# A change to a kernel

A Trainium2 kernel in raw Bass. Each change is traced through the code before it is run; then its result is given, and at the end why.

## The reference

~~~python
import numpy as np
import jax
import jax.numpy as jnp
def _softmax(x, axis=-1):
    return jax.nn.softmax(x, axis=axis)
def _gelu(x):
    return jax.nn.gelu(x, approximate=True)
def _silu(x):
    return jax.nn.silu(x)
def _sigmoid(x):
    return jax.nn.sigmoid(x)
def _layernorm(x, axis=-1, eps=1e-05):
    m = jnp.mean(x, axis=axis, keepdims=True)
    v = jnp.var(x, axis=axis, keepdims=True)
    return (x - m) / jnp.sqrt(v + eps)
def _scatter_add(tgt, idx, src, axis=0):
    return tgt.at[idx].add(src)
def _segment_sum(src, seg, n):
    return jax.ops.segment_sum(src, seg, n)
kernel_name = 'mk_adaln_d1_jaxref_r4_6c6e47'
def setup_inputs(seed: int=0):
    np.random.seed(seed)
    _w = jnp.asarray
    def _L0_attn_setup():
        import jax, jax.numpy as jnp
        import numpy as np
        D_MODEL = 256
        N_HEADS = 16
        HEAD_DIM = D_MODEL // N_HEADS
        NEG_INF = jnp.float32(-1e+30)
        def _alibi_causal_mask(S, dtype):
            q = jnp.arange(S)[:, None]
            k = jnp.arange(S)[None, :]
            return jnp.where(k <= q, -(q - k).astype(dtype), NEG_INF)
        key = jax.random.key(seed)
        ks = jax.random.split(key, 5)
        B, S, D = (4, 512, D_MODEL)
        scale = 1.0 / np.sqrt(D)
        x = jax.random.normal(ks[0], (B, S, D), dtype=jnp.float32)
        w_qkv = jax.random.normal(ks[1], (3 * D, D), dtype=jnp.float32) * scale
        b_qkv = jnp.zeros((3 * D,), dtype=jnp.float32)
        w_out = jax.random.normal(ks[2], (D, D), dtype=jnp.float32) * scale
        b_out = jnp.zeros((D,), dtype=jnp.float32)
        return {'x': x, 'w_qkv': w_qkv, 'b_qkv': b_qkv, 'w_out': w_out, 'b_out': b_out}
    _L0_attn_in = _L0_attn_setup()
    def _L0_ffn_setup():
        import jax, jax.numpy as jnp
        import numpy as np
        TOP_P = 0.3
        key = jax.random.key(seed)
        k1, k2, k3, k4 = jax.random.split(key, 4)
        B, S, D, H, E = (4, 1024, 256, 256, 8)
        x = jax.random.normal(k1, (B, S, D), dtype=jnp.float32)
        gate_W = jax.random.normal(k2, (E, D), dtype=jnp.float32) / np.float32(np.sqrt(D))
        expert_W = jax.random.normal(k3, (E, H, D), dtype=jnp.float32) / np.float32(np.sqrt(D))
        out_W = jax.random.normal(k4, (D, H), dtype=jnp.float32) / np.float32(np.sqrt(H))
        return {'x': x, 'gate_W': gate_W, 'expert_W': expert_W, 'out_W': out_W}
    _L0_ffn_in = _L0_ffn_setup()
    _L0_c = _w((lambda *s: np.random.randn(*s).astype(np.float32) * 0.05)(32, 256))
    _L0_wmod = _w((lambda *s: np.random.randn(*s).astype(np.float32) * 0.05)(256, 6 * 256) * 256 ** (-0.5))
    _d = {'L0_attn_x': _L0_attn_in['x'], 'L0_attn_w_qkv': _L0_attn_in['w_qkv'], 'L0_attn_b_qkv': _L0_attn_in['b_qkv'], 'L0_attn_w_out': _L0_attn_in['w_out'], 'L0_attn_b_out': _L0_attn_in['b_out'], 'L0_ffn_gate_W': _L0_ffn_in['gate_W'], 'L0_ffn_expert_W': _L0_ffn_in['expert_W'], 'L0_ffn_out_W': _L0_ffn_in['out_W'], 'L0_c': _L0_c, 'L0_wmod': _L0_wmod}
    _x0 = _d['L0_attn_x']
    _d['L0_attn_x'] = jax.random.normal(jax.random.fold_in(jax.random.key(seed), 1), (32, 512, 256), dtype=_x0.dtype)
    del _x0
    return _d
def reference(L0_attn_x, L0_attn_w_qkv, L0_attn_b_qkv, L0_attn_w_out, L0_attn_b_out, L0_ffn_gate_W, L0_ffn_expert_W, L0_ffn_out_W, L0_c, L0_wmod):
    def _L0_attn_ref(x, w_qkv, b_qkv, w_out, b_out):
        import jax, jax.numpy as jnp
        import numpy as np
        D_MODEL = 256
        N_HEADS = 16
        HEAD_DIM = D_MODEL // N_HEADS
        NEG_INF = jnp.float32(-1e+30)
        def _alibi_causal_mask(S, dtype):
            q = jnp.arange(S)[:, None]
            k = jnp.arange(S)[None, :]
            return jnp.where(k <= q, -(q - k).astype(dtype), NEG_INF)
        B, S, D = x.shape
        H, hd = (N_HEADS, HEAD_DIM)
        qkv = x @ w_qkv.T + b_qkv
        q, k, v = jnp.split(qkv, 3, axis=-1)
        q = q.reshape(B, S, H, hd).transpose(0, 2, 1, 3)
        k = k.reshape(B, S, H, hd).transpose(0, 2, 1, 3)
        v = v.reshape(B, S, H, hd).transpose(0, 2, 1, 3)
        scores = jnp.einsum('bhqd,bhkd->bhqk', q, k) / np.sqrt(hd)
        scores = scores + _alibi_causal_mask(S, scores.dtype)
        probs = jax.nn.softmax(scores, axis=-1)
        out = jnp.einsum('bhqk,bhkd->bhqd', probs, v)
        out = out.transpose(0, 2, 1, 3).reshape(B, S, D)
        return out @ w_out.T + b_out
    def _L0_ffn_ref(x, gate_W, expert_W, out_W):
        import jax, jax.numpy as jnp
        import numpy as np
        TOP_P = 0.3
        B, S, D = x.shape
        E = gate_W.shape[0]
        N = B * S
        p = jax.nn.softmax(jnp.einsum('bsd,ed->bse', x, gate_W), axis=-1).reshape(N, E)
        tpi = (p > TOP_P).astype(jnp.int32)
        cnt = jnp.sum(tpi[:, :, None] == jnp.arange(E)[None, None, :], axis=1)
        scale = cnt.astype(x.dtype) * p
        x2 = x.reshape(N, D)
        h = jnp.einsum('nd,ehd->neh', x2, expert_W)
        final = jnp.einsum('neh,ne->nh', h, scale)
        out = jnp.einsum('nh,dh->nd', final, out_W).reshape(B, S, D)
        return out
    x = L0_attn_x
    mod = (_silu(L0_c) @ L0_wmod).reshape(L0_c.shape[0], 6, 1, -1)
    sa, ca, ga, sb, cb, gb = (mod[:, 0], mod[:, 1], mod[:, 2], mod[:, 3], mod[:, 4], mod[:, 5])
    ga = (2 * (ga >= 0) - 1) * jnp.maximum(jnp.abs(ga), 0.25)
    gb = (2 * (gb >= 0) - 1) * jnp.maximum(jnp.abs(gb), 0.25)
    h = _layernorm(x, axis=-1) * (1 + ca) + sa
    x = x + ga * _L0_attn_ref(h, L0_attn_w_qkv, L0_attn_b_qkv, L0_attn_w_out, L0_attn_b_out)
    h = _layernorm(x, axis=-1) * (1 + cb) + sb
    x = x + gb * _L0_ffn_ref(h, L0_ffn_gate_W, L0_ffn_expert_W, L0_ffn_out_W)
    return x
_drawn_inputs = setup_inputs
def setup_inputs(seed=0):
    import zlib
    import numpy as np
    out = dict(_drawn_inputs(seed))
    spreads = {'L0_attn_b_qkv': (0.0, 0.294), 'L0_attn_b_out': (0.0, 0.32)}
    factors = {}
    for name, (base, spread) in spreads.items():
        noise = np.random.default_rng([zlib.crc32(name.encode()), seed]).standard_normal(out[name].shape)
        drawn = base * np.exp(spread * noise) if base else spread * noise
        out[name] = jnp.asarray(drawn.astype(out[name].dtype))
    for name, factor in factors.items():
        out[name] = (out[name] * factor).astype(out[name].dtype)
    return out
~~~

## The kernel

This version passes the check below. Parts that the changes do not touch are left out, as marked.

~~~python
from contextlib import ExitStack
import numpy as np
import concourse.bass as bass
from concourse import mybir
F32 = mybir.dt.float32
F16 = mybir.dt.float16
BF16 = mybir.dt.bfloat16
ALU = mybir.AluOpType
ACT = mybir.ActivationFunctionType
AX = mybir.AxisListType
P = 128
WS = 16.0
FS = 4 * WS * WS
QONE = 64.0
EPS = 1e-5
TOP_P = 0.3
SLOTS = 16
LOADS = 14
TURNED_AT, ROWS_AT, SET_DVE = 16, 24, 32
SET_PE = 2
STACK_DMAS = 10
def build(nc, x, w_qkv, b_qkv, w_out, b_out, gate_w, expert_w, out_w, cond, wmod,
          ident_d, mask_kq_d, mask_qk_d, kaug_d, out):
    NB, S, D = x.shape
    H, HD = 16, 16
    QT = S // P
    DC = D // P
    E = gate_w.shape[0]
    HP = H // 2
    assert (S, D, QT, DC) == (512, 256, 4, 2) and E == 8
    ctx = ExitStack()
    with ctx:
        def sb(name, shape, dt):
            return ctx.enter_context(nc.sbuf_tensor(name, shape, dt))
        def sem(name):
            return ctx.enter_context(nc.semaphore(name))
        def dram(name, shape, dt):
            return nc.dram_tensor(name, shape, dt, kind="Internal").ap()
        ps = ctx.enter_context(nc.psum_tensor("ps", [P, 8, 512], F32))
        ST, MX, PVB, MISC = 0, 3, 5, 6
        ident = sb("ident", [P, P], F32)
        identb = sb("identb", [P, P], BF16)
        mask_kq = sb("mask_kq", [P, P], BF16)
        mask_qk = sb("mask_qk", [P, P], BF16)
        wqkv_hi = sb("wqkv_hi", [P, DC, 3 * D], F16)
        wqkv_lo = sb("wqkv_lo", [P, DC, 3 * D], F16)
# ... lines 47 to 52 left out
        bqk = sb("bqk", [P, 4], F32)
        bv = sb("bv", [P, DC], F32)
        modT = sb("modT", [P, NB, 8], F32)
        zrow = sb("zrow", [2, 4 * S], F16)
        qs = sb("qs", [P, HP, S], F16)
        kz = sb("kz", [P, H, S], F16)
        prob = sb("prob", [P, 8, 10 * P], F32)
        va = sb("va", [P, QT, H, 32], F32)
# ... lines 61 to 63 left out
        xa = sb("xa", [P, QT, D], F32)
        xn_a = sb("xn_a", [P, QT, D], F32)
# ... lines 66 to 68 left out
        ve_a = sb("ve_a", [P, QT], F32)
        nm_a = sb("nm_a", [P, QT], F32)
        rs_a = sb("rs_a", [P, QT], F32)
# ... lines 72 to 88 left out
        x1 = sb("x1", [P, QT, D], F32)
        xn_c = sb("xn_c", [P, QT, D], F32)
# ... lines 91 to 93 left out
        ve_c = sb("ve_c", [P, QT], F32)
        nm_c = sb("nm_c", [P, QT], F32)
        rs_c = sb("rs_c", [P, QT], F32)
# ... lines 97 to 116 left out
        def lend(rows, *dims):
            size = int(np.prod(dims))
            got = spare[0:rows, taken[0]:taken[0] + size]
            taken[0] += size
            if len(dims) == 2:
                got = got.rearrange("p (a b) -> p a b", a=dims[0])
            if len(dims) == 3:
                got = got.rearrange("p (a b c) -> p a b c", a=dims[0], b=dims[1])
            return got
        wq_nat, wo_nat, ow_nat = lend(P, 6, D), lend(P, DC, D), lend(P, DC, D)
        ex_nat, g_nat, c_nat = lend(P, 2, DC, D), lend(E, D), lend(NB, D)
        wm_nat, b_raw, bo_bc = lend(P, DC, 6 * D), lend(P, 4), lend(NB, D)
        c_exp, c_silu, c_silu_t = lend(NB, D), lend(NB, D), lend(P, DC, NB)
        g_sgn, g_abs, mrow = lend(NB, 2 * D), lend(NB, 2 * D), lend(NB, 3 * D)
        ow_t = vst[:, 0:2, :]
        qk_d = dram("qk_d", [2, 2, 2, P, S], F16)
        negm_d = dram("negm_d", [4, 16, P], F16)
        ou_d = dram("ou_d", [4 * P, S], F32)
# ... lines 135 to 142 left out
        for name in ("ld_w", "set_dve", "set_pe", "set_act", "set_ready", "rows_stored", "kaug_loaded",
                     "xa_loaded", "moda_loaded", "lna_stats", "lna_aggr", "lna_ready", "rsa_ready", "xna_ready",
                     "ta_ready", "hfa_ready", "hha_ready", "hla_ready", "qk_ready", "qk_hi", "qk_lo",
                     "qk_stored0", "qk_stored1", "qk_stored2", "qk_stored3", "stack_loaded0", "stack_loaded1",
                     "v_ready", "v_evicted", "va_ready", "mx_ready", "mx_read", "mt_ready", "nm_ready",
                     "nm_stored", "aug_loaded", "st_ready", "exp_done", "pv_done", "ou_ready", "ou_stored",
                     "zc_loaded", "oc_loaded", "zr_ready", "rz_stored", "rz_loaded", "om_ready", "oh_ready",
                     "ol_ready", "out_ready", "ot_ready", "x1_ready", "xc_loaded", "ga_loaded", "xg_ready",
# ... lines 151 to 155 left out
        def wait(eng, name, value, passed=None):
            if isinstance(value, int) and value <= 0:
                return
            eng.wait_ge(s[name], value)
            if passed and not isinstance(value, int):
                eng.sem_inc(s[passed], 1)
        SIDE = {
            0: [("ta", 0, 1, 0), ("ta", 1, 1, 1)],
            2: [("qk", 0, 1, 0), ("mt", 1, 0, 1)],
            3: [("t2", 0, -2, 0), ("t2", 1, -2, 1)],
            4: [("qk", 1, 1, 0)],
            5: [("gate", 0, -2, 1)],
            6: [("moe", 0, -2, 0), ("mt", 2, 0, 1)],
            7: [("moe", 1, -2, 0)],
            8: [("qk", 2, 1, 1)],
            9: [("qk", 3, 1, 0)],
            10: [("moe", 2, -2, 1), ("mt", 3, 0, 0)],
            11: [("moe", 3, -2, 1)],
            12: [("v", 0, 1, 0)],
            13: [("v", 1, 1, 1)],
            14: [("out", 0, -1, 0), ("mt", 0, 1, 1)],
            15: [("out", 1, -1, 0)],
        }
        READ = {"ta": ("hha_ready", 2), "qk": ("qk_lo", 4), "mt": ("nm_ready", 4), "t2": ("hhc_ready", 2),
                "gate": ("gate_step", 8), "moe": ("zs_ready", 4), "v": ("v_evicted", 2), "out": ("ot_ready", 2)}
        def live(b):
            return not isinstance(b, int) or 0 <= b < NB
        def iterations(eng, one, first=-2):
            for i in range(first, 2):
                one(i)
            with eng.Fori(2, NB - 2) as i:
                one(i)
            for i in range(NB - 2, NB + 2):
                one(i)
        def side(i, t):
            for name, n, off, bank in SIDE.get(t, []):
                if live(i + off):
                    yield name, n, i + off, bank
# ... lines 194 to 202 left out
                    return None
            return None
        def max_at(i, t):
            return (i + 1, t - 10) if t >= 10 else (i, t + 6)
        PCOL = [0, 512, 1024, 896]
        CHUNK = [(0, 512, [0]), (512, 512, [1, 3]), (1024, 256, [2])]
        MPART = [[3], [2, 0], [1]]
        @block.sync
        def _(sp):
            n = [0]
            def ld(dst, src, **kw):
                sp.dma_start(dst, src, **kw).then_inc(s["ld_w"], 16)
                n[0] += 1
# ... lines 216 to 221 left out
            ld(g_nat, gate_w)
            ld(c_nat, cond)
            ld(wm_nat, wmod.rearrange("(k p) n -> p k n", p=P))
            ld(mask_kq[:], mask_kq_d)
            ld(mask_qk[:], mask_qk_d)
            ld(b_raw, b_qkv[0:2 * D].rearrange("(c p) -> p c", p=P), allow_slow_non_contiguous=True)
            ld(bv[:], b_qkv[2 * D:3 * D].rearrange("(c p) -> p c", p=P), allow_slow_non_contiguous=True)
            ld(bo_bc, b_out.rearrange("(o d) -> o d", o=1).broadcast_to([NB, D]))
            assert n[0] == LOADS, n[0]
            sp.wait_ge(s["set_ready"], 3)
            sp.dma_start(kz[0:3, :, :], kaug_d).then_inc(s["kaug_loaded"], 16)
            wait(sp, "set_dve", ROWS_AT, "passed_sp")
            sp.dma_start(rows_d, mrow).then_inc(s["rows_stored"], 16)
            sp.wait_ge(s["rows_stored"], 16)
            sp.wait_ge(s["kaug_loaded"], 16)
            wait(sp, "set_dve", SET_DVE, "passed_sp")
            wait(sp, "set_pe", SET_PE, "passed_sp")
            wait(sp, "set_ready", 3, "passed_sp")
            def load_a(b):
                wait(sp, "xna_ready", b * QT, "passed_sp")
                sp.dma_start(xa[:], x[b].rearrange("(t p) d -> p t d", p=P)).then_inc(s["xa_loaded"], 16)
                wait(sp, "hha_ready", b * 2, "passed_sp")
                sp.dma_start(mod_a[:], modT[:, b, 0:4]).then_inc(s["moda_loaded"], 16)
            def store_qk(b, n):
                wait(sp, "qk_lo", b * 4 + n + 1, "passed_sp")
                wait(sp, f"stack_loaded{n // 2}", b * STACK_DMAS * 16, "passed_sp")
                sp.dma_start(qk_d[n % 2, n // 2].rearrange("l p t -> p l t"), qk_st[:, n % 2]).then_inc(
                    s[f"qk_stored{n}"], 16)
            def load_stack(b, c):
                wait(sp, f"qk_stored{2 * c}", (b + 1) * 16, "passed_sp")
                wait(sp, f"qk_stored{2 * c + 1}", (b + 1) * 16, "passed_sp")
                wait(sp, "st_ready", b * 48 - 48 + 24 * (c + 1), "passed_sp")
                done = s[f"stack_loaded{c}"]
                pr = slice(4 * c, 4 * c + 4)
                sp.dma_start(qs[1:3, pr, :], zrow[:].rearrange("p (a t) -> p a t", a=4)).then_inc(done, 16)
                for r, part in enumerate((0, 0, 1)):
                    sp.dma_start(qs[32 * (r + 1):32 * (r + 2), pr, :],
                                 qk_d[0, c, part].rearrange("(a r) t -> r a t", a=4)).then_inc(done, 16)
                for r, part in enumerate((0, 1, 0)):
                    for j in range(2):
                        lo = 32 * (r + 1) + 16 * j
                        sp.dma_start(kz[lo:lo + 16, 8 * c + j:8 * c + 8:2, :],
                                     qk_d[1, c, part].rearrange("(a j r) t -> j r a t", a=4, j=2)[j]
                                     ).then_inc(done, 16)
            def store_negm(b, g):
                wait(sp, "nm_ready", b * 4 + g + 1, "passed_sp")
                wait(sp, "aug_loaded", (b * 4 + g) * 16, "passed_sp")
                sp.dma_start(negm_d[g], negm[:]).then_inc(s["nm_stored"], 16)
            def load_aug(b, g):
                wait(sp, "nm_stored", (b * 4 + g + 1) * 16, "passed_sp")
                sp.dma_start(qs[1:3, 2 * g:2 * g + 2, :],
# ... lines 273 to 307 left out
            def load_modc(b):
                wait(sp, "hhc_ready", b * 2, "passed_sp")
                sp.dma_start(mod_c[:], modT[:, b, 4:8]).then_inc(s["modc_loaded"], 16)
            def store_res(b):
                wait(sp, "res_ready", (b + 1) * 2, "passed_sp")
                sp.dma_start(out[b].rearrange("(t p) d -> p t d", p=P), res[:]).then_inc(s["res_stored"], 16)
            SP = {
                0: [(load_stack, 1, 0)],
                1: [(load_gb, None, -2)],
                2: [(load_c, None, -1), (store_negm, 1, 0)],
                3: [(load_aug, 1, 0), (load_a, None, 2)],
                4: [(store_qk, 0, 1), (store_ou, 3, -1)],
                5: [(load_ga, None, -1), (load_o, None, -1), (store_qk, 1, 1)],
                6: [(store_negm, 2, 0)],
                7: [(load_aug, 2, 0), (store_rz, None, -1)],
                8: [(load_stack, 0, 1), (load_rz, None, -1), (store_ou, 0, 0)],
                10: [(store_qk, 2, 1), (store_negm, 3, 0)],
                11: [(load_aug, 3, 0), (store_qk, 3, 1)],
                12: [(store_ou, 1, 0), (load_modc, None, -1)],
                13: [(store_res, None, -2)],
                14: [(store_negm, 0, 1)],
                15: [(load_aug, 0, 1)],
            }
            SP[0].append((store_ou, 2, -1))
            def one(i):
                for t in range(SLOTS):
                    for f, n, off in SP.get(t, []):
                        if live(i + off):
                            f(*([i + off] if n is None else [i + off, n]))
# ... lines 337 to 339 left out
        def _(pe):
# ... lines 341 to 368 left out
            for n, part in enumerate((2, 5)):
                for k in range(DC):
                    x_ = mm(ps[0:NB, 1, n * D:(n + 1) * D], c_silu_t[:, k, :],
                            wm_nat[:, k, part * D:(part + 1) * D], start=(k == 0), stop=(k == DC - 1))
            x_.then_inc(s["set_pe"], 1)
            pe.wait_ge(s["set_dve"], SET_DVE)
            pe.wait_ge(s["set_ready"], 3)
            pe.wait_ge(s["kaug_loaded"], 16)
            def products(dst, pairs, last_sem=None):
                for n, (a, b) in enumerate(pairs):
                    x_ = mm(dst, a, b, start=(n == 0), stop=(n == len(pairs) - 1))
# ... lines 380 to 444 left out
            def scores(b, h, n):
                if h % 4 == 0 and n == 0:
                    wait(pe, "aug_loaded", (b * 4 + h // 4 + 1) * 16)
                wait(pe, "exp_done", b * 48 + 3 * h + n - 2)
                col = 0
                for kt in CHUNK[n][2]:
                    w = (QT - kt) * P
                    mm(ps[:, ST + n, col:col + w], kz[:, h, kt * P:(kt + 1) * P], qs[:, h // 2, kt * P:],
                       start=True, stop=False)
                    x_ = mm(ps[:, ST + n, col:col + P], identb[:], mask_kq[:], start=False, stop=True)
                    col += w
                x_.then_inc(s["st_ready"], 1)
            def row_scores(b, h, n):
                if h % 8 == 0 and n == 0:
                    wait(pe, f"stack_loaded{h // 8}", (b + 1) * STACK_DMAS * 16)
                wait(pe, "mx_read", b * 48 + 3 * h + n - 1)
                bank = MX + (3 * h + n) % 2
                col = 0
                for qt in MPART[n]:
# ... lines 464 to 467 left out
                    col += w
                x_.then_inc(s["mx_ready"], 1)
            def weigh(b, g, kt):
                if kt == 0:
                    wait(pe, "exp_done", b * 48 + 12 * (g + 1))
                    wait(pe, "va_ready", b * 4 + g + 1)
                    wait(pe, "ou_ready", b * 4 + g)
                for j in range(4):
                    h = 4 * g + j
                    w = (QT - kt) * P
                    x_ = mm(ps[32 * j:32 * j + 32, PVB, kt * P:S], va[:, kt, h, :],
                            prob[:, h % 8, PCOL[kt]:PCOL[kt] + w], start=(kt == 0), stop=(kt == QT - 1))
                x_.then_inc(s["pv_done"], 1)
            def one(i):
                for t in range(SLOTS):
# ... lines 483 to 503 left out
        def _(act):
            act.wait_ge(s["ld_w"], LOADS * 16)
            nc.scalar.activation(c_exp, c_nat, ACT.Exp, scale=-1.0).then_inc(s["set_act"], 1)
            wait(act, "set_dve", SET_DVE)
            wait(act, "set_ready", 3)
            wait(act, "rows_stored", 16)
            def exp(b, h, n):
                if n == 0 and h % 4 == 0:
                    wait(act, "pv_done", b * 16 + h - 4)
                wait(act, "st_ready", b * 48 + 3 * h + n + 1)
                at, w, _ = CHUNK[n]
                nc.scalar.activation(prob[:, h % 8, at:at + w], ps[:, ST + n, 0:w], ACT.Exp,
                                     scale=1.0 / FS).then_inc(s["exp_done"], 1)
            def turned(b, n, bank, ready, mod, loaded, hf, hh, hf_sem, hh_sem, hl_sem, users):
                wait(act, ready, b * 2 + n + 1)
                wait(act, loaded, (b + 1) * 16)
                wait(act, hl_sem, b * 2)
                for name, per in users:
# ... lines 522 to 576 left out
            def one(i):
                for t in range(SLOTS):
# ... lines 579 to 585 left out
                        exp(i, t, 2)
                    for name, n, b, bank in side(i, t):
                        side_step(name, n, b, bank)
                    if t == 5 and live(i - 2):
                        gate_exp(i - 2)
                    if t == 11 and live(i - 1):
                        o_hi(i - 1)
            iterations(act, one)
        @block.vector
        def _(dve):
            v = nc.vector
            k = [0]
            def step(ins):
                k[0] += 1
                ins.then_inc(s["set_dve"], 1)
                dve.wait_ge(s["set_dve"], k[0])
# ... lines 602 to 608 left out
            def split(hi, lo, src):
                step(v.tensor_scalar(hi, src, WS, None, ALU.mult))
                step(v.scalar_tensor_tensor(lo, src, WS, hi, ALU.mult, ALU.subtract))
# ... lines 612 to 618 left out
                split(gw_hi[:, c, :], gw_lo[:, c, :], flat[:, (20 + c) * P:(20 + c) * P + E])
                step(v.tensor_copy(c_silu_t[:, c, :], flat[:, (22 + c) * P:(22 + c) * P + NB]))
            step(v.tensor_scalar(bqk[:], b_raw, WS, None, ALU.mult))
            assert k[0] == TURNED_AT, k[0]
            dve.wait_ge(s["set_pe"], 2)
            g = ps[0:NB, 1, :]
            step(v.tensor_scalar(g_sgn, g, 0.0, 2.0, ALU.is_ge, ALU.mult))
# ... lines 626 to 636 left out
            for c in range(DC):
                split(moe_hi[:, c, :], moe_lo[:, c, :], ps[:, 6 + c, :])
            assert k[0] == SET_DVE, k[0]
            dve.wait_ge(s["set_ready"], 3)
            dve.wait_ge(s["rows_stored"], 16)
            def stats(b, xt, st, mv, ve, nm, loaded, names, norm, rs):
                wait(dve, *loaded)
                wait(dve, norm, b * QT)
                s_st, s_ag, s_rdy = names
                for t in range(QT):
                    v.bn_stats(st[:, t, :], xt[:, t, :]).then_inc(s[s_st], 1)
                wait(dve, s_st, (b + 1) * QT, "passed_dve")
                for t in range(QT):
                    v.bn_aggr(mv[:, t, :], st[:, t, :]).then_inc(s[s_ag], 1)
                wait(dve, s_ag, (b + 1) * QT)
                wait(dve, rs, b)
                v.tensor_scalar(ve[:], mv[:, :, 1], EPS, None, ALU.add).then_inc(s[s_rdy], 1)
                v.tensor_scalar(nm[:], mv[:, :, 0], -1.0, None, ALU.mult).then_inc(s[s_rdy], 1)
# ... lines 655 to 684 left out
            def gates(b, src):
                N = 8
# ... lines 687 to 713 left out
            def maxima(b, h, n):
                g, j = h // 4, h % 4
                if n == 0 and j == 0:
                    wait(dve, "mt_ready", b * 4 + g - 3)
                wait(dve, "mx_ready", b * 48 + 3 * h + n + 1)
                bank = MX + (3 * h + n) % 2
                col = 0
                for qt in MPART[n]:
                    w = (qt + 1) * P
                    x_ = v.tensor_reduce(mxt[:, g, 4 * j + qt:4 * j + qt + 1], ps[:, bank, col:col + w], AX.X, ALU.max)
                    col += w
                x_.then_inc(s["mx_read"], 1)
            def invert(b):
                wait(dve, "zc_loaded", (b + 1) * 16)
                wait(dve, "rz_stored", b * 16)
                v.reciprocal(zr[:], zc[:]).then_inc(s["zr_ready"], 1)
            def normalise(b):
                wait(dve, "oc_loaded", (b + 1) * 32)
                wait(dve, "rz_loaded", (b + 1) * 32)
                wait(dve, "ol_ready", b * 2)
                v.tensor_tensor(om[:], oc[:], rz[:], ALU.mult).then_inc(s["om_ready"], 1)
# ... lines 735 to 740 left out
            def one(i):
                for t in range(SLOTS):
# ... lines 743 to 745 left out
                        maxima(bm, hm, 1)
                    for name, n, b, bank in side(i, t):
                        side_step(name, n, b, bank)
                    if t == 0 and live(i - 2):
                        stats(i - 2, x1, st_c, mv_c, ve_c, nm_c, ("x1_ready", (i - 2 + 1) * 2),
                              ("lnc_stats", "lnc_aggr", "lnc_ready"), "xnc_ready", "rsc_ready")
                    if t == 12 and live(i + 2):
                        stats(i + 2, xa, st_a, mv_a, ve_a, nm_a, ("xa_loaded", (i + 2 + 1) * 16),
                              ("lna_stats", "lna_aggr", "lna_ready"), "xna_ready", "rsa_ready")
                    if t == 7 and live(i - 1):
                        invert(i - 1)
                    if t == 11 and live(i - 1):
                        normalise(i - 1)
                        o_lo(i - 1)
                    if live(bm):
                        maxima(bm, hm, 2)
            iterations(dve, one)
        @block.gpsimd
        def _(pool):
# ... lines 765 to 768 left out
            q.memset(neg_half[:], -0.5)
            q.memset(zrow[:], 0.0).then_inc(s["set_ready"], 1)
            pool.wait_ge(s["set_ready"], 2)
            q.memset(qs[0:1, :, :], QONE).then_inc(s["set_ready"], 1)
            pool.wait_ge(s["set_ready"], 3)
            pool.wait_ge(s["rows_stored"], 16)
            wait(pool, "set_dve", SET_DVE, "passed_pool")
            wait(pool, "set_pe", SET_PE, "passed_pool")
            def norm(b, xt, xn, ve, nm, rs, ready, rs_sem, xn_sem, turned_sem):
                wait(pool, ready, (b + 1) * 2, "passed_pool")
                q.tensor_tensor(rs[:], ve[:], neg_half[:], ALU.pow).then_inc(s[rs_sem], 1)
                wait(pool, rs_sem, b + 1, "passed_pool")
                wait(pool, turned_sem, b * 2, "passed_pool")
                for t in range(QT):
                    q.tensor_scalar(xn[:, t, :], xt[:, t, :], nm[:, t:t + 1], rs[:, t:t + 1], ALU.add,
                                    ALU.mult).then_inc(s[xn_sem], 1)
            def spread(b, g):
                wait(pool, "v_evicted", (b + 1) * 2, "passed_pool")
                wait(pool, "pv_done", b * 16 - 4 * (3 - g), "passed_pool")
                q.tensor_scalar(va[:, :, 4 * g:4 * g + 4, 0:HD],
                                vst[:, :, 64 * g:64 * g + 64].rearrange("p t (h d) -> p t h d", h=4),
                                1.0, 0.0, ALU.mult, ALU.add).then_inc(s["va_ready"], 1)
            def add_bias(b):
                wait(pool, "xc_loaded", (b + 1) * 16, "passed_pool")
                wait(pool, "ga_loaded", (b + 1) * 16, "passed_pool")
                wait(pool, "x1_ready", b * 2, "passed_pool")
                q.tensor_tensor(xg[:], xc[:], ga_bc[:, 1:2, :].broadcast_to([P, QT, D]), ALU.add).then_inc(s["xg_ready"], 1)
            def residual(b, n):
                wait(pool, "ot_ready", b * 2 + n + 1, "passed_pool")
                wait(pool, "xg_ready", b + 1, "passed_pool")
                wait(pool, "lnc_stats", b * QT, "passed_pool")
                wait(pool, "xnc_ready", b * QT, "passed_pool")
                wait(pool, "res_ready", b * 2, "passed_pool")
                q.tensor_tensor(x1[:, 2 * n:2 * n + 2, :], ot[:, 2 * n:2 * n + 2, :], xg[:, 2 * n:2 * n + 2, :],
                                ALU.add).then_inc(s["x1_ready"], 1)
            def finish(b, n):
                wait(pool, "zs_ready", b * 4 + 2 * n + 2, "passed_pool")
                wait(pool, "gb_loaded", (b + 1) * 16, "passed_pool")
                wait(pool, "res_ready", b * 2, "passed_pool")
                t = slice(2 * n, 2 * n + 2)
                q.tensor_tensor(zg[:, t, :], zs[:, t, :], gb_bc[:].rearrange("p (o d) -> p o d", o=1).broadcast_to([P, 2, D]),
                                ALU.mult).then_inc(s["zg_ready"], 1)
                wait(pool, "zg_ready", b * 2 + n + 1, "passed_pool")
                wait(pool, "res_stored", b * 16, "passed_pool")
                q.tensor_tensor(res[:, t, :], zg[:, t, :], x1[:, t, :], ALU.add).then_inc(s["res_ready"], 1)
            def one(i):
                if live(i - 2):
                    norm(i - 2, x1, xn_c, ve_c, nm_c, rs_c, "lnc_ready", "rsc_ready", "xnc_ready", "t2_ready")
                if live(i):
                    for g in range(3):
                        spread(i, g)
                    spread(i, 3)
                if live(i - 2):
                    finish(i - 2, 0)
                if live(i - 1):
                    add_bias(i - 1)
                if live(i - 2):
                    finish(i - 2, 1)
                if live(i + 2):
                    norm(i + 2, xa, xn_a, ve_a, nm_a, rs_a, "lna_ready", "rsa_ready", "xna_ready", "ta_ready")
                if live(i - 1):
                    residual(i - 1, 0)
                    residual(i - 1, 1)
            iterations(pool, one)
_INS = ["L0_attn_x", "L0_attn_w_qkv", "L0_attn_b_qkv", "L0_attn_w_out", "L0_attn_b_out", "L0_ffn_gate_W",
        "L0_ffn_expert_W", "L0_ffn_out_W", "L0_c", "L0_wmod"]
def constants():
    import ml_dtypes
    at = np.arange(P)
    later = at[:, None] > at[None, :]
    kq = np.where(later, -1e30, 0.0).astype(ml_dtypes.bfloat16)
    aug = np.zeros((3, 16, 512), np.float16)
    aug[0] = np.arange(512) * (FS / QONE)
    aug[1, 0::2] = FS
    aug[2, 1::2] = FS
    return {"ident": np.eye(P, dtype=np.float32), "mask_kq": kq, "mask_qk": np.ascontiguousarray(kq.T), "kaug": aug}
def kernel(**inputs):
    import concourse.bacc as bacc
    from concourse.bass_utils import run_bass_kernel_spmd
# ... lines 848 to 850 left out
    args = [nc.dram_tensor(f"in_{name}", a.shape, mybir.dt.from_np(a.dtype), kind="ExternalInput").ap()
            for name, a in arrays.items()]
    shape = arrays["L0_attn_x"].shape
    out = nc.dram_tensor("out_0", shape, F32, kind="ExternalOutput").ap()
# ... lines 855 to 858 left out
~~~

## The check

Each version is built for the chip and then run in the instruction-level simulator with its race detector on. The run must end, and the outputs must be finite and agree with the reference within bounds. A version can fail by a data race, a semaphore race, a deadlock, NaN or inf, wrong values, a read of memory that it has not written, or a refusal by the build. The simulator fills memory that was never written with NaN and refuses most reads of bytes that still belong to an earlier tile. The race detector takes semaphore waits and drains, with what follows from them, as order. Queue order serves between TensorE's matmuls and transposes, except in the row-tile case below; on another engine it does not order a compute instruction's write after an earlier compute instruction's read, whatever the distance. It also counts as data races, when nothing orders them, two engines on one PSUM bank and 32-partition quadrant, reads included; two matmuls from different row tiles of one tiling mode into one bank and quadrant; and two Pool instructions in which different Q7 cores both read or both write the same 16 partitions, the cores being counted from each operand's start partition. A wait on an engine's compute instruction covers its earlier compute instructions. Most reads of SBUF or PSUM bytes last written under another tensor's name are refused, padding included.

## Change 1, to the kernel above

~~~diff
--- before.py
+++ after.py
@@ -15,12 +15,12 @@
 EPS = 1e-5
 TOP_P = 0.3
 SLOTS = 16
-LOADS = 14
-TURNED_AT, ROWS_AT, SET_DVE = 16, 24, 32
+LOADS = 13
+TURNED_AT, ROWS_AT, SET_DVE = 17, 25, 33
 SET_PE = 2
 STACK_DMAS = 10
 def build(nc, x, w_qkv, b_qkv, w_out, b_out, gate_w, expert_w, out_w, cond, wmod,
-          ident_d, mask_kq_d, mask_qk_d, kaug_d, out):
+          ident_d, mask_qk_d, kaug_d, out):
     NB, S, D = x.shape
     H, HD = 16, 16
     QT = S // P
@@ -40,7 +40,6 @@
         ST, MX, PVB, MISC = 0, 3, 5, 6
         ident = sb("ident", [P, P], F32)
         identb = sb("identb", [P, P], BF16)
-        mask_kq = sb("mask_kq", [P, P], BF16)
         mask_qk = sb("mask_qk", [P, P], BF16)
         wqkv_hi = sb("wqkv_hi", [P, DC, 3 * D], F16)
         wqkv_lo = sb("wqkv_lo", [P, DC, 3 * D], F16)
@@ -53,7 +52,7 @@
         bqk = sb("bqk", [P, 4], F32)
         bv = sb("bv", [P, DC], F32)
         modT = sb("modT", [P, NB, 8], F32)
-        zrow = sb("zrow", [2, 4 * S], F16)
+        zrow = sb("zrow", [2, 2 * S], F16)
         qs = sb("qs", [P, HP, S], F16)
         kz = sb("kz", [P, H, S], F16)
         prob = sb("prob", [P, 8, 10 * P], F32)
@@ -128,6 +127,7 @@
         wm_nat, b_raw, bo_bc = lend(P, DC, 6 * D), lend(P, 4), lend(NB, D)
         c_exp, c_silu, c_silu_t = lend(NB, D), lend(NB, D), lend(P, DC, NB)
         g_sgn, g_abs, mrow = lend(NB, 2 * D), lend(NB, 2 * D), lend(NB, 3 * D)
+        m_nat = lend(P, P)
         ow_t = vst[:, 0:2, :]
         qk_d = dram("qk_d", [2, 2, 2, P, S], F16)
         negm_d = dram("negm_d", [4, 16, P], F16)
@@ -144,6 +144,7 @@
                      "xa_loaded", "moda_loaded", "lna_stats", "lna_aggr", "lna_ready", "rsa_ready", "xna_ready",
                      "ta_ready", "hfa_ready", "hha_ready", "hla_ready", "qk_ready", "qk_hi", "qk_lo",
                      "qk_stored0", "qk_stored1", "qk_stored2", "qk_stored3", "stack_loaded0", "stack_loaded1",
+                     "stack_loaded2", "stack_loaded3", "masked",
                      "v_ready", "v_evicted", "va_ready", "mx_ready", "mx_read", "mt_ready", "nm_ready",
                      "nm_stored", "aug_loaded", "st_ready", "exp_done", "pv_done", "ou_ready", "ou_stored",
                      "zc_loaded", "oc_loaded", "zr_ready", "rz_stored", "rz_loaded", "om_ready", "oh_ready",
@@ -160,20 +161,20 @@
             if passed and not isinstance(value, int):
                 eng.sem_inc(s[passed], 1)
         SIDE = {
-            0: [("ta", 0, 1, 0), ("ta", 1, 1, 1)],
-            2: [("qk", 0, 1, 0), ("mt", 1, 0, 1)],
-            3: [("t2", 0, -2, 0), ("t2", 1, -2, 1)],
-            4: [("qk", 1, 1, 0)],
-            5: [("gate", 0, -2, 1)],
-            6: [("moe", 0, -2, 0), ("mt", 2, 0, 1)],
-            7: [("moe", 1, -2, 0)],
-            8: [("qk", 2, 1, 1)],
-            9: [("qk", 3, 1, 0)],
-            10: [("moe", 2, -2, 1), ("mt", 3, 0, 0)],
-            11: [("moe", 3, -2, 1)],
-            12: [("v", 0, 1, 0)],
-            13: [("v", 1, 1, 1)],
-            14: [("out", 0, -1, 0), ("mt", 0, 1, 1)],
+            0: [("ta", 0, 1, 0), ("ta", 1, 1, 1), ("mt", 1, 0, 0)],
+            2: [("qk", 0, 1, 1)],
+            3: [("qk", 1, 1, 0)],
+            4: [("t2", 0, -2, 1), ("t2", 1, -2, 0), ("mt", 2, 0, 1)],
+            5: [("v", 0, 1, 0)],
+            6: [("gate", 0, -2, 1)],
+            7: [("moe", 0, -2, 0)],
+            8: [("qk", 2, 1, 1), ("mt", 3, 0, 0)],
+            9: [("qk", 3, 1, 1)],
+            10: [("moe", 1, -2, 0)],
+            11: [("moe", 2, -2, 1)],
+            12: [("moe", 3, -2, 0), ("mt", 0, 1, 1)],
+            13: [("v", 1, 1, 0)],
+            14: [("out", 0, -1, 1)],
             15: [("out", 1, -1, 0)],
         }
         READ = {"ta": ("hha_ready", 2), "qk": ("qk_lo", 4), "mt": ("nm_ready", 4), "t2": ("hhc_ready", 2),
@@ -203,9 +204,9 @@
                     return None
             return None
         def max_at(i, t):
-            return (i + 1, t - 10) if t >= 10 else (i, t + 6)
-        PCOL = [0, 512, 1024, 896]
-        CHUNK = [(0, 512, [0]), (512, 512, [1, 3]), (1024, 256, [2])]
+            return (i + 1, t - 8) if t >= 8 else (i, t + 8)
+        CHUNK = [[(0, 0, 1), (1, 1, 1), (2, 2, 1), (3, 3, 1)], [(0, 1, 3), (2, 3, 1)], [(1, 2, 2)]]
+        PCOL = {0: 4 * P, 1: 8 * P, 2: 7 * P}
         MPART = [[3], [2, 0], [1]]
         @block.sync
         def _(sp):
@@ -222,8 +223,7 @@
             ld(g_nat, gate_w)
             ld(c_nat, cond)
             ld(wm_nat, wmod.rearrange("(k p) n -> p k n", p=P))
-            ld(mask_kq[:], mask_kq_d)
-            ld(mask_qk[:], mask_qk_d)
+            ld(m_nat, mask_qk_d)
             ld(b_raw, b_qkv[0:2 * D].rearrange("(c p) -> p c", p=P), allow_slow_non_contiguous=True)
             ld(bv[:], b_qkv[2 * D:3 * D].rearrange("(c p) -> p c", p=P), allow_slow_non_contiguous=True)
             ld(bo_bc, b_out.rearrange("(o d) -> o d", o=1).broadcast_to([NB, D]))
@@ -244,24 +244,26 @@
                 sp.dma_start(mod_a[:], modT[:, b, 0:4]).then_inc(s["moda_loaded"], 16)
             def store_qk(b, n):
                 wait(sp, "qk_lo", b * 4 + n + 1, "passed_sp")
-                wait(sp, f"stack_loaded{n // 2}", b * STACK_DMAS * 16, "passed_sp")
+                for g in (n // 2 * 2, n // 2 * 2 + 1):
+                    wait(sp, f"stack_loaded{g}", b * STACK_DMAS * 16, "passed_sp")
                 sp.dma_start(qk_d[n % 2, n // 2].rearrange("l p t -> p l t"), qk_st[:, n % 2]).then_inc(
                     s[f"qk_stored{n}"], 16)
-            def load_stack(b, c):
+            def load_stack(b, g):
+                c, at = g // 2, 64 * (g % 2)
                 wait(sp, f"qk_stored{2 * c}", (b + 1) * 16, "passed_sp")
                 wait(sp, f"qk_stored{2 * c + 1}", (b + 1) * 16, "passed_sp")
-                wait(sp, "st_ready", b * 48 - 48 + 24 * (c + 1), "passed_sp")
-                done = s[f"stack_loaded{c}"]
-                pr = slice(4 * c, 4 * c + 4)
-                sp.dma_start(qs[1:3, pr, :], zrow[:].rearrange("p (a t) -> p a t", a=4)).then_inc(done, 16)
+                wait(sp, "st_ready", b * 48 - 48 + 12 * (g + 1), "passed_sp")
+                done = s[f"stack_loaded{g}"]
+                pr = slice(2 * g, 2 * g + 2)
+                sp.dma_start(qs[1:3, pr, :], zrow[:].rearrange("p (a t) -> p a t", a=2)).then_inc(done, 16)
                 for r, part in enumerate((0, 0, 1)):
                     sp.dma_start(qs[32 * (r + 1):32 * (r + 2), pr, :],
-                                 qk_d[0, c, part].rearrange("(a r) t -> r a t", a=4)).then_inc(done, 16)
+                                 qk_d[0, c, part, at:at + 64, :].rearrange("(a r) t -> r a t", a=2)).then_inc(done, 16)
                 for r, part in enumerate((0, 1, 0)):
                     for j in range(2):
                         lo = 32 * (r + 1) + 16 * j
-                        sp.dma_start(kz[lo:lo + 16, 8 * c + j:8 * c + 8:2, :],
-                                     qk_d[1, c, part].rearrange("(a j r) t -> j r a t", a=4, j=2)[j]
+                        sp.dma_start(kz[lo:lo + 16, 4 * g + j:4 * g + 4:2, :],
+                                     qk_d[1, c, part, at:at + 64, :].rearrange("(a j r) t -> j r a t", a=2, j=2)[j]
                                      ).then_inc(done, 16)
             def store_negm(b, g):
                 wait(sp, "nm_ready", b * 4 + g + 1, "passed_sp")
@@ -312,23 +314,21 @@
                 wait(sp, "res_ready", (b + 1) * 2, "passed_sp")
                 sp.dma_start(out[b].rearrange("(t p) d -> p t d", p=P), res[:]).then_inc(s["res_stored"], 16)
             SP = {
-                0: [(load_stack, 1, 0)],
-                1: [(load_gb, None, -2)],
-                2: [(load_c, None, -1), (store_negm, 1, 0)],
-                3: [(load_aug, 1, 0), (load_a, None, 2)],
-                4: [(store_qk, 0, 1), (store_ou, 3, -1)],
-                5: [(load_ga, None, -1), (load_o, None, -1), (store_qk, 1, 1)],
-                6: [(store_negm, 2, 0)],
-                7: [(load_aug, 2, 0), (store_rz, None, -1)],
-                8: [(load_stack, 0, 1), (load_rz, None, -1), (store_ou, 0, 0)],
-                10: [(store_qk, 2, 1), (store_negm, 3, 0)],
-                11: [(load_aug, 3, 0), (store_qk, 3, 1)],
-                12: [(store_ou, 1, 0), (load_modc, None, -1)],
-                13: [(store_res, None, -2)],
-                14: [(store_negm, 0, 1)],
-                15: [(load_aug, 0, 1)],
+                0: [(load_stack, 3, 0), (store_ou, 2, -1)],
+                1: [(load_gb, None, -2), (store_negm, 1, 0)],
+                2: [(load_aug, 1, 0), (load_c, None, -1)],
+                3: [(store_qk, 0, 1), (load_a, None, 2)],
+                4: [(store_qk, 1, 1), (store_ou, 3, -1)],
+                5: [(load_stack, 0, 1), (store_negm, 2, 0), (load_o, None, -1)],
+                6: [(load_aug, 2, 0), (load_ga, None, -1)],
+                7: [(store_rz, None, -1)],
+                8: [(load_stack, 1, 1), (load_rz, None, -1), (store_ou, 0, 0)],
+                9: [(store_negm, 3, 0), (store_qk, 2, 1)],
+                10: [(load_aug, 3, 0), (store_qk, 3, 1)],
+                12: [(load_stack, 2, 1), (store_ou, 1, 0), (load_modc, None, -1)],
+                13: [(store_negm, 0, 1), (store_res, None, -2)],
+                14: [(load_aug, 0, 1)],
             }
-            SP[0].append((store_ou, 2, -1))
             def one(i):
                 for t in range(SLOTS):
                     for f, n, off in SP.get(t, []):
@@ -447,16 +447,14 @@
                     wait(pe, "aug_loaded", (b * 4 + h // 4 + 1) * 16)
                 wait(pe, "exp_done", b * 48 + 3 * h + n - 2)
                 col = 0
-                for kt in CHUNK[n][2]:
-                    w = (QT - kt) * P
-                    mm(ps[:, ST + n, col:col + w], kz[:, h, kt * P:(kt + 1) * P], qs[:, h // 2, kt * P:],
-                       start=True, stop=False)
-                    x_ = mm(ps[:, ST + n, col:col + P], identb[:], mask_kq[:], start=False, stop=True)
-                    col += w
+                for kt, qt, w in CHUNK[n]:
+                    x_ = mm(ps[:, ST + n, col:col + w * P], kz[:, h, kt * P:(kt + 1) * P],
+                            qs[:, h // 2, qt * P:(qt + w) * P], start=True, stop=True)
+                    col += w * P
                 x_.then_inc(s["st_ready"], 1)
             def row_scores(b, h, n):
-                if h % 8 == 0 and n == 0:
-                    wait(pe, f"stack_loaded{h // 8}", (b + 1) * STACK_DMAS * 16)
+                if h % 4 == 0 and n == 0:
+                    wait(pe, f"stack_loaded{h // 4}", (b + 1) * STACK_DMAS * 16)
                 wait(pe, "mx_read", b * 48 + 3 * h + n - 1)
                 bank = MX + (3 * h + n) % 2
                 col = 0
@@ -470,13 +468,19 @@
             def weigh(b, g, kt):
                 if kt == 0:
                     wait(pe, "exp_done", b * 48 + 12 * (g + 1))
+                    wait(pe, "masked", b * 16 + 4 * (g + 1))
                     wait(pe, "va_ready", b * 4 + g + 1)
                     wait(pe, "ou_ready", b * 4 + g)
                 for j in range(4):
                     h = 4 * g + j
-                    w = (QT - kt) * P
-                    x_ = mm(ps[32 * j:32 * j + 32, PVB, kt * P:S], va[:, kt, h, :],
-                            prob[:, h % 8, PCOL[kt]:PCOL[kt] + w], start=(kt == 0), stop=(kt == QT - 1))
+                    x_ = mm(ps[32 * j:32 * j + 32, PVB, kt * P:(kt + 1) * P], va[:, kt, h, :],
+                            prob[:, h % 8, kt * P:(kt + 1) * P], start=(kt == 0), stop=(kt == QT - 1))
+                if kt < QT - 1:
+                    for j in range(4):
+                        h = 4 * g + j
+                        w = (QT - 1 - kt) * P
+                        x_ = mm(ps[32 * j:32 * j + 32, PVB, (kt + 1) * P:S], va[:, kt, h, :],
+                                prob[:, h % 8, PCOL[kt]:PCOL[kt] + w], start=False, stop=False)
                 x_.then_inc(s["pv_done"], 1)
             def one(i):
                 for t in range(SLOTS):
@@ -511,7 +515,7 @@
                 if n == 0 and h % 4 == 0:
                     wait(act, "pv_done", b * 16 + h - 4)
                 wait(act, "st_ready", b * 48 + 3 * h + n + 1)
-                at, w, _ = CHUNK[n]
+                at, w = [(0, 512), (512, 512), (1024, 256)][n]
                 nc.scalar.activation(prob[:, h % 8, at:at + w], ps[:, ST + n, 0:w], ACT.Exp,
                                      scale=1.0 / FS).then_inc(s["exp_done"], 1)
             def turned(b, n, bank, ready, mod, loaded, hf, hh, hf_sem, hh_sem, hl_sem, users):
@@ -586,9 +590,9 @@
                         exp(i, t, 2)
                     for name, n, b, bank in side(i, t):
                         side_step(name, n, b, bank)
-                    if t == 5 and live(i - 2):
+                    if t == 6 and live(i - 2):
                         gate_exp(i - 2)
-                    if t == 11 and live(i - 1):
+                    if t == 10 and live(i - 1):
                         o_hi(i - 1)
             iterations(act, one)
         @block.vector
@@ -619,6 +623,7 @@
                 split(gw_hi[:, c, :], gw_lo[:, c, :], flat[:, (20 + c) * P:(20 + c) * P + E])
                 step(v.tensor_copy(c_silu_t[:, c, :], flat[:, (22 + c) * P:(22 + c) * P + NB]))
             step(v.tensor_scalar(bqk[:], b_raw, WS, None, ALU.mult))
+            step(v.tensor_copy(mask_qk[:], m_nat))
             assert k[0] == TURNED_AT, k[0]
             dve.wait_ge(s["set_pe"], 2)
             g = ps[0:NB, 1, :]
@@ -746,7 +751,7 @@
                         maxima(bm, hm, 1)
                     for name, n, b, bank in side(i, t):
                         side_step(name, n, b, bank)
-                    if t == 0 and live(i - 2):
+                    if t == 1 and live(i - 2):
                         stats(i - 2, x1, st_c, mv_c, ve_c, nm_c, ("x1_ready", (i - 2 + 1) * 2),
                               ("lnc_stats", "lnc_aggr", "lnc_ready"), "xnc_ready", "rsc_ready")
                     if t == 12 and live(i + 2):
@@ -754,8 +759,9 @@
                               ("lna_stats", "lna_aggr", "lna_ready"), "xna_ready", "rsa_ready")
                     if t == 7 and live(i - 1):
                         invert(i - 1)
+                    if t == 10 and live(i - 1):
+                        normalise(i - 1)
                     if t == 11 and live(i - 1):
-                        normalise(i - 1)
                         o_lo(i - 1)
                     if live(bm):
                         maxima(bm, hm, 2)
@@ -811,37 +817,44 @@
                 wait(pool, "zg_ready", b * 2 + n + 1, "passed_pool")
                 wait(pool, "res_stored", b * 16, "passed_pool")
                 q.tensor_tensor(res[:, t, :], zg[:, t, :], x1[:, t, :], ALU.add).then_inc(s["res_ready"], 1)
+            def mask(b, h):
+                wait(pool, "exp_done", b * 48 + 3 * h + 1, "passed_pool")
+                d = prob[:, h % 8, 0:4 * P].rearrange("p (a t) -> p a t", a=4)
+                q.affine_select(out=d, in_=d, compare_op=ALU.is_ge, fill=0.0, base=0, pattern=[[0, 4], [1, P]],
+                                channel_multiplier=-1).then_inc(s["masked"], 1)
             def one(i):
-                if live(i - 2):
-                    norm(i - 2, x1, xn_c, ve_c, nm_c, rs_c, "lnc_ready", "rsc_ready", "xnc_ready", "t2_ready")
-                if live(i):
-                    for g in range(3):
-                        spread(i, g)
-                    spread(i, 3)
-                if live(i - 2):
-                    finish(i - 2, 0)
-                if live(i - 1):
-                    add_bias(i - 1)
-                if live(i - 2):
-                    finish(i - 2, 1)
-                if live(i + 2):
-                    norm(i + 2, xa, xn_a, ve_a, nm_a, rs_a, "lna_ready", "rsa_ready", "xna_ready", "ta_ready")
-                if live(i - 1):
-                    residual(i - 1, 0)
-                    residual(i - 1, 1)
+                for t in range(SLOTS):
+                    if live(i):
+                        mask(i, t)
+                    if t == 1 and live(i - 2):
+                        norm(i - 2, x1, xn_c, ve_c, nm_c, rs_c, "lnc_ready", "rsc_ready", "xnc_ready", "t2_ready")
+                    if t == 0 and live(i):
+                        for g in range(3):
+                            spread(i, g)
+                    if t == 4 and live(i):
+                        spread(i, 3)
+                    if t == 5 and live(i - 1):
+                        add_bias(i - 1)
+                    if t == 11 and live(i - 2):
+                        finish(i - 2, 0)
+                    if t == 12 and live(i + 2):
+                        norm(i + 2, xa, xn_a, ve_a, nm_a, rs_a, "lna_ready", "rsa_ready", "xna_ready", "ta_ready")
+                    if t == 13 and live(i - 2):
+                        finish(i - 2, 1)
+                    if t == 15 and live(i - 1):
+                        residual(i - 1, 0)
+                        residual(i - 1, 1)
             iterations(pool, one)
 _INS = ["L0_attn_x", "L0_attn_w_qkv", "L0_attn_b_qkv", "L0_attn_w_out", "L0_attn_b_out", "L0_ffn_gate_W",
         "L0_ffn_expert_W", "L0_ffn_out_W", "L0_c", "L0_wmod"]
 def constants():
-    import ml_dtypes
     at = np.arange(P)
-    later = at[:, None] > at[None, :]
-    kq = np.where(later, -1e30, 0.0).astype(ml_dtypes.bfloat16)
+    qk = np.where(at[None, :] > at[:, None], -1e30, 0.0).astype(np.float32)
     aug = np.zeros((3, 16, 512), np.float16)
     aug[0] = np.arange(512) * (FS / QONE)
     aug[1, 0::2] = FS
     aug[2, 1::2] = FS
-    return {"ident": np.eye(P, dtype=np.float32), "mask_kq": kq, "mask_qk": np.ascontiguousarray(kq.T), "kaug": aug}
+    return {"ident": np.eye(P, dtype=np.float32), "mask_qk": qk, "kaug": aug}
 def kernel(**inputs):
     import concourse.bacc as bacc
     from concourse.bass_utils import run_bass_kernel_spmd
~~~

### Trace

1. The diff, hunk by hunk.
- Constants: `LOADS` 14 to 13; `TURNED_AT, ROWS_AT, SET_DVE` 16/24/32 to 17/25/33. `mask_kq` and its input go.
- `zrow` shrinks to `[2, 2*S]`. `m_nat` joins the `lend` area.
- Semaphores `stack_loaded2`, `stack_loaded3`, `masked` are added.
- `SIDE`, `SP` and `max_at` are rescheduled; banks of the side steps change.
- `CHUNK` and `PCOL`: prob columns 0:512 now hold the four diagonal blocks.
- SP: one mask load; `load_stack` works per group of four heads.
- PE: `scores` loses the mask matmul; `row_scores` waits per group; `weigh` splits diagonal and rest, and waits `masked`.
- ACT and DVE: slots of `gate_exp`, `o_hi`, `stats`, `normalise` move; one copy fills `mask_qk`.
- Pool: `mask` with `affine_select`, spread over slots. Constants: `mask_qk` in float32.

2. Set-up counts. Two mask loads become one, so 13 loads. One extra `step` before the `TURNED_AT` assert makes 17, and the later eight and eight give 25 and 33. `m_nat` takes 128 more floats; the lent sizes add to 9796, now 9924. The size of `spare` is not printed, so this is not judged further. `v.tensor_copy(mask_qk[:], m_nat)` is a legal SBUF cast, and -1e30 fits bf16. The new `qk` array equals the former transpose: k > q gets -1e30. The dictionary order ident, mask_qk, kaug matches the signature. Closed on those lines.

3. Stack loads. A group has 1 + 3 + 6 = 10 DMAs, matching `STACK_DMAS = 10`. For g = 3: c = 1, at = 64, pairs 6:8, heads 12..15; 64 rows split as (2, 32) for q and (2, 2, 16) for k. `zrow` 1024 columns fill two pairs of 512. Overwriting: `b * 48 - 48 + 12 * (g + 1)` is 48b for g = 3, all scores of b-1; for g = 0 it is 48b-36, heads 0..3. The DRAM scratch is rewritten only after both `stack_loaded{g}` of that half reach 160b. Closed by the loop in `store_qk`.

4. Order of the rescheduled queues, iteration i. q/k steps 0 and 1 of i+1 run at slots 2 and 3, their stores at SP 3 and 4, `load_stack(0)` at SP 5, and the row scores of group 0 at slot 8. Group 1 loads at SP 8 and is read at 12; group 2 loads at 12, after stores at 9 and 10, and is read at slot 0; group 3 loads at 0, is read at 4. Maxima steps `mt` at 0, 4, 8, 12 follow the last row score of their group, and negm/aug at SP 1/2, 5/6, 9/10, 13/14 come before scores at 4, 8, 12, 0.

5. Can Pool now hold up PE? `weigh` waits `masked` for 16b+4(g+1). Pool reaches `mask(i,3)` after `norm(i-2)` at slot 1, which needs DVE `stats` at slot 1, which needs `residual` from the earlier slot 15. `add_bias` at Pool slot 5 needs `load_ga` at SP 6; SP gets there after `store_negm(2)`, fed by `mt` at slot 4. None of those needs `mask(i,6)`. `finish` at 11 and 13 follows moe 1 at slot 10 and moe 3 at slot 12; `residual` at 15 follows out 1. `spread(i,3)` needs `pv_done` 16i, which exp of head 4 needs too. No cycle shows on the printed lines. `before`, `row_scores`' middle, the PE slot code and `side_step` are partly left out, so reuse of one MISC bank within slot 0 (ta 0 and mt 1) rests on code not printed.

6. PSUM bits in `weigh`. kt = 0 writes columns 0:128 with `start=True`; the Trainium skill's PSUM page says this clears the whole bank on that quadrant. The following `start=False` on 128:512 overwrites, since the bits are clear. kt = 1 adds at 128:256, then 256:512; kt = 3 adds at 384:512. Each j has its own quadrant. Columns of prob: kt 0 at 512 width 384, kt 1 at 1024 width 256, kt 2 at 896 width 128; these match CHUNK. The sums are correct.

7. Is `mask` ordered and correct? It waits `exp_done` 48b+3h+1, chunk 0 of that head; chunks 1 and 2 write other columns. PE waits `masked`; exp reuses slot h % 8 after `pv_done` 16b+h-4, which follows PE's wait. The condition t - p >= 0 keeps q >= k, with keys on partitions. The operand is float32 in SBUF, legal for Pool as to memory. Races close here.

8. What does exp now receive on the diagonal? Formerly `mask_kq` put -1e30 on future keys before exp. `aug[0] = arange * (FS/QONE)` times the `QONE` row gives FS·k, and rows 1 and 2 subtract the row maximum. So the argument after `scale=1.0 / FS` is s(q,k) + k - m(q), and m(q) covers only k <= q because `mask_qk` still masks the row scores. For q = 0, m = s(0,0), and at k = 127 the argument is 127 plus a score difference of a few units. Float32 exp overflows near 88.7, so this is inf. Key columns from about 90 on do so for q = 0, and several next rows follow.

9. Does something remove the inf before it matters? `affine_select` with `fill=0.0` would replace every future key, and PE reads only afterwards, so a true select leaves a finite numerator and denominator. Yet the inf is written to `prob` by ACT and read by Pool in every head of every batch. No clamp stands between `ps[:, ST + n, 0:w]` and `prob`. The ScalarE pages list special results and a high saturation for exp but do not say that overflow stays finite. Nothing printed shows whether the run tolerates an inf in an intermediate result; if the select multiplies by a mask, inf times 0 is NaN as well.

10. Weighing. The counts, layouts, accumulation bits and orders traced hold. The fault met first is the overflow of exp on the unmasked diagonal, certain on every schedule, at head 0 of batch 0. It would be harmless only if intermediate infinities are accepted and the select discards them cleanly. The forecast is an inf on the way, with a pass as the main alternative.

Verdict before the run: it produces NaN or inf (chance of passing: 37 in 100).

### Result

The version produced NaN or inf.

~~~text
NonfiniteError: dt.float32@ps_set:[[4096, 128], [1, 512]]_acted has 2961 nonfinite elements, 4.51812744140625%
~~~

## Trying a fix

Step 8 found this: `ps_set` is the PSUM tensor `ps`, `acted` its exp on ACT, and [128, 512] matches chunk 0's four diagonal blocks. Of 65536 elements 2961 are 4.518 percent, near the pairs with k - q past about 89.

~~~diff
--- before.py
+++ after.py
@@ -850,5 +850,5 @@
 def constants():
     at = np.arange(P)
-    qk = np.where(at[None, :] > at[:, None], -1e30, 0.0).astype(np.float32)
+    qk = np.where(at[None, :] > at[:, None], -1e30, 64.0 * FS).astype(np.float32)
     aug = np.zeros((3, 16, 512), np.float16)
     aug[0] = np.arange(512) * (FS / QONE)
~~~

Each row maximum likely gains 64, so the worst future argument is about 63 plus a score difference, below 88.7; the division cancels the shift. 64·FS is exact in bf16. Past terms sit near e^-64, with about 23 units left before underflow. Risks: the left-out row-score and negm lines may scale the mask differently, and a scheduling or bank fault may have been hidden. A pass is likelier than not. Chance of passing: 72 in 100.

The patched version passed the check.

The pass confirms that a diagonal shift keeps Exp's results finite here and that outputs stay within bounds; it was not run on a chip. The patch cures the overflow and keeps the select after Exp. It rested on a guess that left-out lines add `mask_qk` unscaled to the row scores. A row whose maximum lies outside its diagonal block gains less than 64. Given up is underflow room: about 23 units remain.

## Why change 1 failed

The rule comes from the check: a nonfinite value in an activation result ends the run, even one that a later select would discard. Before the change, the `identb[:], mask_kq[:]` matmul in `scores` lowered future keys ahead of Exp; `affine_select` comes only after `exp_done`. Whether a chip is harmed is unclear: that hangs on what Exp gives on overflow and how the select treats inf.

The trace in hindsight. Step 8 decided it, by the missing mask before Exp and the argument of 127 at q = 0, k = 127. The result settles step 9's open question of tolerance: an inf in an intermediate activation ends the run. Step 9's possible NaN from the select was not run, since the patched version hands the select finite values. Step 2's unprinted size of `spare` and step 5's bank reuse in slot 0 rested on left-out lines. The patched version leaves both as change 1 made them and passes, which closes them for the simulator only.

To carry over. When a causal mask moves from before Exp to a select after it, bound the Exp argument over the entries that the row maximum does not cover; with an ALiBi term that grows with k, a 128-wide diagonal block reaches 127 plus a score difference.
